# A change to a kernel

A Trainium2 kernel in raw Bass. Each change is traced through the code before it is run; then its result is given, and at the end why.

## The inputs

The reference program's inputs, by name, type and shape:

~~~text
dense_ctx: float32 [512, 16]
ids: int32 [512, 50]
tbl_0: float32 [1250, 300]
tbl_1: float32 [12500, 300]
tbl_2: float32 [1250, 300]
tbl_3: float32 [1250, 300]
tbl_4: float32 [1000, 300]
tbl_5: float32 [1000, 300]
tbl_6: float32 [1250, 300]
tbl_7: float32 [12500, 300]
tbl_8: float32 [12500, 300]
tbl_9: float32 [1250, 300]
tbl_10: float32 [1000, 300]
tbl_11: float32 [1250, 300]
tbl_12: float32 [12500, 300]
tbl_13: float32 [1000, 300]
tbl_14: float32 [1250, 300]
tbl_15: float32 [1250, 300]
tbl_16: float32 [1250, 300]
tbl_17: float32 [1250, 300]
tbl_18: float32 [1250, 300]
tbl_19: float32 [12500, 300]
tbl_20: float32 [1000, 300]
tbl_21: float32 [1000, 300]
tbl_22: float32 [1250, 300]
tbl_23: float32 [1250, 300]
tbl_24: float32 [1000, 300]
tbl_25: float32 [1000, 300]
tbl_26: float32 [1250, 300]
tbl_27: float32 [12500, 300]
tbl_28: float32 [1250, 300]
tbl_29: float32 [1000, 300]
tbl_30: float32 [1000, 300]
tbl_31: float32 [1000, 300]
tbl_32: float32 [1000, 300]
tbl_33: float32 [1000, 300]
tbl_34: float32 [1250, 300]
tbl_35: float32 [1000, 300]
tbl_36: float32 [1000, 300]
tbl_37: float32 [1250, 300]
tbl_38: float32 [1000, 300]
tbl_39: float32 [1250, 300]
tbl_40: float32 [1000, 300]
tbl_41: float32 [1000, 300]
tbl_42: float32 [1000, 300]
tbl_43: float32 [1250, 300]
tbl_44: float32 [1250, 300]
tbl_45: float32 [1250, 300]
tbl_46: float32 [1000, 300]
tbl_47: float32 [1000, 300]
tbl_48: float32 [1000, 300]
tbl_49: float32 [1000, 300]
r_label_embedding: float32 [512, 200, 300]
W_top1: float32 [216, 512]
b_top1: float32 [512]
W_top2: float32 [512, 256]
b_top2: float32 [256]
W_top3: float32 [256, 1]
L0_rec_w1: float32 [300, 8]
L0_rec_b1: float32 [8]
L0_rec_w2: float32 [8, 1]
L0_rec_w3: float32 [300, 8]
L0_rec_b3: float32 [8]
L0_rec_w4: float32 [8, 1]
L0_rec_w5: float32 [600, 300]
L0_rec_b5: float32 [300]
L0_rec_w6: float32 [300, 300]
L0_rec_b6: float32 [300]
L0_rec_w7: float32 [44850, 300]
L0_rec_b7: float32 [300]
L0_rec_w8: float32 [600, 300]
L0_rec_b8: float32 [300]
L0_rec_v: float32 [300, 4]
~~~

## The kernel

This version passes the check below. Lines that stand in the diff are not repeated here, as marked.

~~~python
from contextlib import ExitStack
import numpy as np
import concourse.bass as bass
from concourse import mybir
F32 = mybir.dt.float32
F32R = mybir.dt.float32r
I32 = mybir.dt.int32
ALU = mybir.AluOpType
ACT = mybir.ActivationFunctionType
AX = mybir.AxisListType
P = 128
B, F, E, K = 512, 50, 300, 200
T = 8
C = 4
BT = B // P
EC, ECH = 3, E // 3
CTX, H1, H2 = 16, 512, 256
KZ = K // 2
PAD = float(np.float32(-2 ** 32 + 1))
PAIRS = E * (E - 1) // 2
DG, TP = 5, 125
MIX = 2 * TP
MR = (E - MIX) // 2
TR = 2 + 2 * DG
ROUNDS = E // 2 // DG
TLAST = TR - 1
HD = E + E // 2
REP = HD - MIX
assert MR * DG == TP and ROUNDS * DG * 2 == E
TH = TR // 2
GF = 10
FG = F // GF
GR = 8
DR = 5
JR = 2
# ... lines 36 to 42 stand in the diff
    if k < 2:
        return k, None
    return (2, k - 2) if k < 2 + DG else (3, (k - 1 - DG) % DG)
def pair_order():
    p = np.arange(TP)
    row = np.stack([MIX + MR * k + p // DG if k < 2 else TP * (block(k)[0] - 2) + p for k in range(TR)])
    shift = np.stack([p % DG if k < 2 else 0 * p + block(k)[1] for k in range(TR)])
    step = DG * (1 + np.arange(ROUNDS))[:, None, None]
    i, j, n = (row + shift) + 0 * step, row + step, row + 0 * step
    there = (step - shift < E // 2) | (n < TP) | (n >= E - (E // 2 - TP))
    return i % E, j % E, there
def build(nc, a, out):
    with ExitStack() as ctx:
        def sb(name, shape, dt=F32):
            return ctx.enter_context(nc.sbuf_tensor(name, shape, dt))
        def pb(name, shape):
            return ctx.enter_context(nc.psum_tensor(name, shape, F32))
        def sem(name):
            return ctx.enter_context(nc.semaphore(name))
        stream = sb("stream", [P, GR, GF * E])
        vi, vj = (stream[:, FG, n * ROUNDS * TR * C:(n + 1) * ROUNDS * TR * C]
                  .rearrange("p (n c) -> p n c", c=C) for n in range(2))
        raw = sb("raw", [P, 2, TH * E])
# ... lines 66 to 74 stand in the diff
        flat = first[:, :, :].rearrange("p t n -> p (t n)")
        taken = [0]
        def part(n):
            taken[0] += n
            assert taken[0] <= TR * B
            return slice(taken[0] - n, taken[0])
        diag = flat[:, part(DR * 2 * P)].rearrange("p (r a n) -> p r a n", r=DR, a=2)
# ... lines 82 to 88 stand in the diff
        ctxT = flat[0:CTX, part(B)]
        wt2 = flat[:, part(4 * H2)].rearrange("p (c n) -> p c n", c=4)
        wt3, bt1, bt2 = flat[:, part(2)], flat[:, part(4)], flat[:, part(2)]
        f7s = flat[:, part(E)]
        f7T = flat[0:ECH, part(EC * P)].rearrange("p (c b) -> p c b", c=EC)
        zT = flat[0:KZ, part(2 * P)].rearrange("p (c b) -> p c b", c=2)
        h1T = flat[:, part(4 * P)].rearrange("p (c b) -> p c b", c=4)
        h2T = flat[:, part(2 * P)].rearrange("p (c b) -> p c b", c=2)
        y_sb = flat[0:1, part(B)]
        z, o8 = flat[:, part(K)], flat[:, part(E)]
        second = sb("second", [P, 4, B])
# ... lines 100 to 106 stand in the diff
        ones = sb("ones", [1, P])
        ids = sb("ids", [P, BT, F], I32)
        sa = sb("sa", [P, 2, F])
        es = sb("es", [P, 2, F])
        pr = sb("pr", [P, 2, 2, F])
        absum = sb("absum", [P, F])
        padded = sb("padded", [P, F], I32)
        padrow = sb("padrow", [P, F])
        nmax = sb("nmax", [P, 2])
        psum_ = sb("psum_", [P, 2])
# ... lines 117 to 124 stand in the diff
        s_wa = sem("w5_w6_w8_loaded")
        s_top = sem("top_weights_loaded")
        s_gat = [sem(f"gathered_{n}") for n in range(GR)]
        s_raw = [sem(f"w7_loaded_{s}") for s in range(2)]
        s_wh = sem("w7_high_ready")
        s_wl = sem("w7_low_ready")
        s_lab = [sem(f"labels_loaded_{s}") for s in range(LR)]
        s_ident = sem("ident_ready")
        s_wsp = sem("score_weights_summed")
        s_wsc = sem("score_weights_ready")
        s_g = sem("g_ready")
        s_gp = sem("g_product_ready")
        s_jf = sem("junk_free")
        s_ajf = sem("act_junk_free")
        s_df = sem("diag_free")
        s_sc = sem("scores_ready")
        s_e1 = sem("score_exp_ready")
        s_ab = sem("abs_ready")
        s_ms = sem("mask_steps")
        s_mx = sem("max_ready")
        s_p = sem("softmax_exp_ready")
        s_rd = sem("rden_ready")
        s_d = [sem("diag1_ready"), sem("diag2_ready")]
        s_pool = sem("pools_summed")
        s_te = sem("tail_evacuated")
        s_tp = sem("tail_products")
        s_hw = sem("h_written")
        s_fi = [sem(f"first_factors_loaded_{n}") for n in range(4)]
        s_se = [sem(f"second_factors_loaded_{n}") for n in range(4)]
        s_cr = sem("cross_ready")
        s_crh = sem("cross_high_ready")
        s_cl = sem("cross_low_ready")
        s_cf = sem("cross_free")
        s_ch = sem("chain_products")
        s_che = sem("chain_evacuated")
        s_o8 = sem("o8_summed")
        s_o8t = sem("o8_taken")
        s_lu = sem("labels_used")
        s_z = sem("z_ready")
        s_zt = sem("z_taken")
        s_ml = sem("tower_products")
        s_mle = sem("tower_evacuated")
        s_out = sem("out_written")
# ... lines 168 to 180 stand in the diff
        def _(sp):
            sp.dma_start(ids[:, :, :], a["ids"].rearrange("(t p) f -> p t f", p=P)).then_inc(s_ids, 16)
            sp.dma_start(w12, a["w24"]).then_inc(s_pre, 16)
            sp.dma_start(wsw, a["w13"]).then_inc(s_pre, 16)
            sp.dma_start(vi, a["vi"]).then_inc(s_v, 16)
            sp.dma_start(vj, a["vj"]).then_inc(s_v, 16)
            sp.dma_start(w5, a["w5"].rearrange("(c p) e -> p c e", p=ECH)).then_inc(s_wa, 16)
            sp.dma_start(w6, a["w6"].rearrange("(c p) e -> p c e", p=ECH)).then_inc(s_wa, 16)
            sp.dma_start(w8[:, :, :], a["w8"].rearrange("(c p) e -> p c e", p=ECH)).then_inc(s_wa, 16)
            for n, name in enumerate(("b5", "b6", "b7", "b8")):
                sp.dma_start(brow[0:1, n, :], a[name].rearrange("(o e) -> o e", o=1)).then_inc(s_wa, 16)
            sp.dma_start(raw[:, 0, :], a["w7"][0, 0]).then_inc(s_raw[0], 16)
            def copies(ap):
# ... lines 194 to 200 stand in the diff
                at = E - MIX
                sp.dma_start(h_copies[0:at, :, bs], copies(hT[ECH - at:ECH, 2, :])).then_inc(s_hw, 16)
                sp.dma_start(h_copies[at:at + ECH, :, bs], copies(hT[:, 0, :])).then_inc(s_hw, 16)
                sp.dma_start(h_copies[at + ECH:REP, :, bs], copies(hT[0:REP - at - ECH, 1, :])).then_inc(s_hw, 16)
            def second_factors(r, n):
                if n < 2:
                    src = h_copies[bass.ds(DG * r + DG + MR * n, MR), :, :].rearrange("r a b -> (r a) b")
# ... lines 208 to 231 stand in the diff
                sp.dma_start(raw[:, s, :], src).then_inc(s_raw[s], 16)
            def round_loads(r, more):
                sp.wait_ge(s_cr, TR * (r - 1) + 2)
                second_factors(r, 0)
                second_factors(r, 1)
                w7_half(r, 1)
                sp.wait_ge(s_cr, TR * (r - 1) + 2 + DG)
                second_factors(r, 2)
                if more:
                    w7_half(r + 1, 0)
# ... lines 242 to 253 stand in the diff
            sp.dma_start(ctxT, a["ctxT"]).then_inc(s_top, 16)
            sp.dma_start(wt2, a["wt2"].rearrange("(c p) n -> p c n", p=P)).then_inc(s_top, 16)
# ... lines 256 to 267 stand in the diff
        def _(pool):
            pool.memset(ident[:, :], 0.0).then_inc(s_ident, 1)
            pool.memset(ones[:, :], 1.0).then_inc(s_ident, 1)
            pool.wait_ge(s_ident, 2)
            pool.affine_select(out=ident[:, :], in_=ident[:, :], compare_op=ALU.not_equal, fill=1.0, base=0,
                               pattern=[[-1, P]], channel_multiplier=1).then_inc(s_ident, 1)
            pool.wait_ge(s_ids, 16)
            for t in range(BT):
                for f in range(F):
                    slot, _ = group(t, f // GF)
                    if f % GF == 0:
                        n = FG * t + f // GF
                        if n == FG:
                            pool.wait_ge(s_g, 1)
                        if n >= GR:
                            pool.wait_ge(s_df, GF * (n - GR + 1) + DR)
                    at = f % GF * E
                    pool.indirect_dma_start(stream[:, slot, at:at + E], None, a[f"tbl_{f}"],
                                            bass.IndirectOffsetOnAxis(ids[:, t, f:f + 1], 0)).then_inc(s_gat[slot], 16)
            with pool.Fori(0, ROUNDS) as r:
                for s in range(2):
                    pool.wait_ge(s_wh, 2 * r + s + 1)
                    pool.tensor_tensor(w7l[:, s, :], raw[:, s, :], w7h[:, s, :].bitcast(F32), ALU.subtract)\
                        .then_inc(s_wl, 1)
        @engines.vector
        def _(dve):
            dve.memset(padrow[:, :], PAD).then_inc(s_jf, JR)
            dve.wait_ge(s_v, 32)
            dve.tensor_tensor(vi, vi, vj, ALU.mult).then_inc(s_gp, 1)
            dve.wait_ge(s_gp, 1)
            dve.tensor_reduce(g[:, :], vi, AX.X, ALU.add).then_inc(s_g, 1)
            dve.wait_ge(s_wsp, 1)
            for n in range(2):
                dve.tensor_copy(wsc[:, n, :], acc[:, n, 0:E + 1]).then_inc(s_wsc, 1)
            dve.wait_ge(s_wsc, 2)
            def score(t, grp, i, j):
                slot, _ = group(t, grp)
                f = DR * i + j
                for s in range(2):
                    dve.wait_ge(s_jf, scored(t) + 2 * (GF * grp + f) + s + 1)
# ... lines 308 to 314 stand in the diff
                dve.wait_ge(s_e1, 2 * (t + 1))
                for s in range(2):
                    dve.copy_predicated(es[:, s, :], padded[:, :], padrow[:, :]).then_inc(s_ms, 1)
                dve.wait_ge(s_ms, 4 * t + 3)
# ... lines 319 to 348 stand in the diff
                    if isinstance(r, int) and r == 0:
                        dve.wait_ge(s_fi[place], 16 * (1 if k < 2 else DG))
                    dve.wait_ge(s_se[place], 16 * (r + 1))
                if not (isinstance(r, int) and r == 0 and k < XB):
                    dve.wait_ge(s_cl, n - XB + 1)
                dve.scalar_tensor_tensor(xp[0:TP, k % XB, :], first[0:TP, k, :], g[0:TP, bass.ds(n, 1)],
                                         second[0:TP, place, :], ALU.mult, ALU.mult).then_inc(s_cr, 1)
            def low(r, k):
                n = TR * r + k
                dve.wait_ge(s_crh, n + 1)
                dve.tensor_tensor(crossl[0:TP, k % CR, :], xp[0:TP, k % XB, :], crossh[0:TP, k % CR, :].bitcast(F32),
                                  ALU.subtract).then_inc(s_cl, 1)
            dve.wait_ge(s_te, STEPS * BT)
            for k in range(TR):
                cross(0, k)
                if k >= AHEAD:
                    low(0, k - AHEAD)
            with dve.Fori(1, ROUNDS - 1) as r:
                for k in range(TR):
                    cross(r, k)
                    low(r if k >= AHEAD else r - 1, (k - AHEAD) % TR)
            for k in range(TLAST):
                cross(ROUNDS - 1, k)
                low(ROUNDS - 1 if k >= AHEAD else ROUNDS - 2, (k - AHEAD) % TR)
            for k in range(TLAST - AHEAD, TLAST):
                low(ROUNDS - 1, k)
            with dve.Fori(0, BT // 2) as h:
                for c in range(2 * LC):
                    if c % LC == 0:
# ... lines 378 to 391 stand in the diff
        def _(act):
            act.wait_ge(s_wsc, 2)
            def absum_of(t, grp, i, j):
                slot, _ = group(t, grp)
                f = DR * i + j
# ... lines 397 to 408 stand in the diff
                                   accum_out=psum_[:, s:s + 1]).then_inc(s_p, 1)
                act.wait_ge(s_p, 2 * (t + 1))
            def chunks(ap):
                return ap.rearrange("p (c b) -> p c b", b=P)
            def tail(t, n):
                if n:
                    act.wait_ge(s_tp, (STEPS - 1) * t + n)
                if n == 0:
                    act.wait_ge(s_pool, t + 1)
                    act.wait_ge(s_rd, t + 1)
                    for s in range(2):
# ... lines 420 to 465 stand in the diff
                act.wait_ge(s_raw[s], 16 * (r + 1))
                if not (isinstance(r, int) and r == 0):
                    act.wait_ge(s_cf, TR * r + TH * (s - 1) + CR)
                act.activation(w7h[:, s, :], raw[:, s, :], ACT.Copy).then_inc(s_wh, 1)
            def cross_high(r, k):
                n = TR * r + k
                act.wait_ge(s_cr, n + 1)
                act.wait_ge(s_cf, n + 1)
                act.activation(crossh[0:TP, k % CR, :], xp[0:TP, k % XB, :], ACT.Copy).then_inc(s_crh, 1)
            def round_(r, tiles, more):
                for k in range(tiles):
                    cross_high(r, k)
                    if k == 2:
                        high(r, 1)
                    if k == 8 and more:
                        high(r + 1, 0)
            high(0, 0)
            round_(0, TR, True)
# ... lines 484 to 514 stand in the diff
            for n in range(2):
                ins = pe.matmul(acc[:, n, 0:E + 1], w12[:, n, :], wsw[:, n, :], start=True, stop=True)
            ins.then_inc(s_wsp, 1)
            pe.wait_ge(s_ident, 3)
            pe.wait_ge(s_wa, 16 * 7)
            pe.wait_ge(s_wsc, 2)
            pe.nop().then_inc(s_df, DR)
            pe.nop().then_inc(s_cf, CR)
            pe.nop().then_inc(s_ajf, 1)
            pe.nop().then_inc(s_zt, 1)
            def weighted(t, grp, i, j, start, stop):
                slot, _ = group(t, grp)
                f = DR * i + j
                for s in range(2):
                    pe.wait_ge(s_d[s], F * t + GF * grp + f + 1)
                    ins = pe.matmul(acc[:, 2 * (t % 2) + s, 0:E], diag[:, j, s, :], stream[:, slot, bass.ds(f * E, E)],
                                    start=start, stop=stop, skip_group_check=True)
                ins.then_inc(s_df, 1)
            def tail(t, n):
                pe.wait_ge(s_te, STEPS * t + n)
                if n == 1:
                    for s in range(2):
# ... lines 537 to 553 stand in the diff
                    slot, count = group(t, grp)
                    pe.wait_ge(s_gat[slot], count)
                    if grp in (0, FG - 1):
                        for f in range(GF):
                            weighted(t, grp, f // DR, f % DR, grp == 0 and f == 0, grp > 0 and f == GF - 1)
                    else:
# ... lines 560 to 574 stand in the diff
                if k % TH == 0:
                    pe.wait_ge(s_wl, 2 * r + k // TH + 1)
                pe.wait_ge(s_cl, TR * r + k + 1)
                s, cols = k // TH, slice(k % TH * E, (k % TH + 1) * E)
                for t in range(BT):
                    bs = slice(t * P, (t + 1) * P)
                    for left, right in ((crossh, w7h), (crossh, w7l), (crossl, w7h)):
                        ins = pe.matmul(acc[:, t, 0:E], left[0:TP, k % CR, bs], right[0:TP, s, cols],
                                        start=False, stop=last and left is crossl, skip_group_check=True)
                ins.then_inc(s_cf, 1)
            with pe.Fori(0, ROUNDS - 1) as r:
                for k in range(TR):
# ... lines 587 to 634 stand in the diff
    lo, hi = np.minimum(i, j), np.maximum(i, j)
    grid = np.full((ROUNDS, TR, P), PAIRS)
    grid[:, :, 0:TP] = np.where(there, lo * (2 * E - 1 - lo) // 2 + hi - lo - 1, PAIRS)
    w7 = np.concatenate([f["L0_rec_w7"], np.zeros((1, E), np.float32)])
    d = {f"tbl_{n}": f[f"tbl_{n}"] for n in range(F)}
    halves = grid.reshape(ROUNDS, 2, TH, P).transpose(0, 1, 3, 2)
    d["w7"] = w7[halves].reshape(ROUNDS, 2, P, TH * E)
    v = np.concatenate([f["L0_rec_v"], np.zeros((1, C), np.float32)])
    for name, n in (("vi", i), ("vj", j)):
        at = np.full((ROUNDS, TR, P), E)
        at[:, :, 0:TP] = np.where(there, n, E)
        d[name] = np.ascontiguousarray(v[at.reshape(ROUNDS * TR, P).T])
    d["ids"] = f["ids"]
    d["w13"] = np.stack([np.concatenate([f[f"L0_rec_w{n}"].T, f[f"L0_rec_b{n}"][:, None]], 1) for n in (1, 3)], 1)
    d["w24"] = np.stack([np.repeat(f[f"L0_rec_w{n}"], P, 1) for n in (2, 4)], 1)
    for n in (5, 6, 8):
        d[f"w{n}"] = f[f"L0_rec_w{n}"]
    for n in (5, 6, 7, 8):
        d[f"b{n}"] = f[f"L0_rec_b{n}"]
    d["lab"] = f["r_label_embedding"].reshape(BT, P, LC, LK * E).transpose(0, 2, 1, 3).reshape(BT * LC, P, LK * E)
    d["wt1"], d["wt2"] = f["W_top1"], f["W_top2"]
    d["wt3"] = np.ascontiguousarray(f["W_top3"].reshape(2, P).T)
    d["bt1"] = np.ascontiguousarray(f["b_top1"].reshape(4, P).T)
    d["bt2"] = np.ascontiguousarray(f["b_top2"].reshape(2, P).T)
    d["ctxT"] = np.ascontiguousarray(f["dense_ctx"].T)
    return {k: np.ascontiguousarray(x) for k, x in d.items()}
def kernel(**inputs):
    import concourse.bacc as bacc
    from concourse.bass_utils import run_bass_kernel_spmd
    nc = bacc.Bacc("TRN2", target_bir_lowering=False, num_devices=1)
    arrays = layout({k: np.asarray(v) for k, v in inputs.items()})
    aps = {k: nc.dram_tensor(f"in_{k}", v.shape, mybir.dt.from_np(v.dtype), kind="ExternalInput").ap()
           for k, v in arrays.items()}
    out = nc.dram_tensor("out_y", (B, 1), F32, kind="ExternalOutput").ap()
    build(nc, aps, out)
    r = run_bass_kernel_spmd(nc, [{f"in_{k}": v for k, v in arrays.items()}], core_ids=[0])
    return r.results[0]["out_y"]
~~~

## The check

Each version is built for the chip and then run in the instruction-level simulator with its race detector on. The run must end, and the outputs must be finite and agree with the reference within bounds. A version can fail by a data race, a semaphore race, a deadlock, NaN or inf, wrong values, a read of memory that it has not written, or a refusal by the build. The simulator fills memory that was never written with NaN and refuses most reads of bytes that still belong to an earlier tile.

## Change 1, to the kernel above

~~~diff
--- before.py
+++ after.py
@@ -36,7 +36,7 @@
 XB = 4
 CR = 4
 LK = 10
-LR = 8
+LR = 10
 LC = K // LK
 assert TR % XB == 0 and TR % CR == 0 and (2 * LC) % LR == 0 and LK == GF and GF == 2 * DR and DR * 2 % JR == 0
 def block(k):
@@ -66,9 +66,8 @@
         w7h = sb("w7h", [P, 2, TH * E], F32R)
         w7l = sb("w7l", [P, 2, TH * E], F32R)
         q_sb = raw[:, 1, 0:2 * E].rearrange("p (a e) -> p a e", a=2)
-        f6s, h_sb = q_sb[:, 0, :], q_sb[:, 1, :]
         qT = raw[0:ECH, 1, 2 * E:2 * E + 2 * EC * P].rearrange("p (c b) -> p c b", c=2 * EC)
-        hT, f6T = qT[:, 0:EC, :], qT[:, EC:2 * EC, :]
+        hT = raw[0:ECH, 1, 2 * E + 2 * EC * P:2 * E + 3 * EC * P].rearrange("p (c b) -> p c b", c=EC)
         w12 = raw[0:T, 1, 0:2 * P].rearrange("p (a n) -> p a n", a=2)
         wsw = raw[0:T, 1, 2 * P:2 * P + 2 * (E + 1)].rearrange("p (a n) -> p a n", a=2)
         first = sb("first", [P, TR, B])
@@ -82,7 +81,7 @@
         wsc = flat[:, part(2 * (E + 1))].rearrange("p (a n) -> p a n", a=2)
         junk = flat[:, part(JR * E)].rearrange("p (r e) -> p r e", r=JR)
         w5 = flat[0:ECH, part(2 * EC * E)].rearrange("p (c e) -> p c e", c=2 * EC)
-        w6 = flat[0:ECH, part(EC * E)].rearrange("p (c e) -> p c e", c=EC)
+        w6 = flat[0:ECH, TR * B - EC * E:TR * B].rearrange("p (c e) -> p c e", c=EC)
         taken[0] = 0
         wt1 = flat[0:KZ, part(2 * H1)].rearrange("p (c n) -> p c n", c=2)
         wt1c = flat[0:CTX, part(H1)]
@@ -100,7 +99,7 @@
         crossh = sb("crossh", [P, CR, B], F32R)
         crossl = sb("crossl", [P, CR, B], F32R)
         w8 = sb("w8", [ECH, 2 * EC, E])
-        o6 = sb("o6", [P, BT, E])
+        f6T = sb("f6T", [ECH, EC, B])
         g = sb("g", [P, ROUNDS * TR])
         ident = sb("ident", [P, P])
         brow = sb("brow", [1, 4, E])
@@ -117,8 +116,7 @@
         rden = sb("rden", [P, 2, 2])
         acc = pb("acc", [P, BT, 512])
         xp = pb("xp", [P, XB, 512])
-        po8 = xp[:, XB - 1, :]
-        ajunk = po8[:, 0:E]
+        ajunk = xp[:, XB - 1, 0:E]
         s_ids = sem("ids_loaded")
         s_pre = sem("pool_weights_loaded")
         s_v = sem("v_loaded")
@@ -168,13 +166,19 @@
         h_plain = nc.dram_tensor("h_plain", (HD, B), F32, kind="Internal").ap()
         h_copies = nc.dram_tensor("h_copies", (REP, DG, B), F32, kind="Internal").ap()
         engines = ctx.enter_context(nc.Block())
+        def labels(n):
+            if n < GR:
+                return stream[:, n, :]
+            return (raw if n == GR else raw)[:, :, :].rearrange("p s n -> p (s n)")[:, 0:LK * E]
         def scored(t):
             return 2 * F * t
         def group(t, n):
             n = FG * t + n
             return n % GR, 16 * GF * (n // GR + 1)
         HWRITES = 6
-        STEPS = 7
+        STEPS = 4
+        TSTEPS = 5
+        TOPS = 7
         CHUNKS = BT * LC
         AHEAD = 2
         @engines.sync
@@ -194,7 +198,7 @@
                 return ap.unsqueeze(1).broadcast_to([ap.shape[0], DG, ap.shape[1]])
             for t in range(BT):
                 bs = slice(t * P, (t + 1) * P)
-                sp.wait_ge(s_te, STEPS * t + 4)
+                sp.wait_ge(s_te, STEPS * t + 3)
                 sp.dma_start(h_plain[0:E, bs].rearrange("(c p) b -> p c b", p=ECH), hT).then_inc(s_hw, 16)
                 sp.dma_start(h_plain[E:E + ECH, bs], hT[:, 0, :]).then_inc(s_hw, 16)
                 sp.dma_start(h_plain[E + ECH:HD, bs], hT[0:HD - E - ECH, 1, :]).then_inc(s_hw, 16)
@@ -208,24 +212,25 @@
                 else:
                     src = h_plain[bass.ds(DG * r + DG + TP * (n - 2), TP), :]
                 sp.dma_start(second[0:TP, n, :], src).then_inc(s_se[n], 16)
-            def first_factors(k):
+            def first_factors(k, count=1):
                 n, shift = block(k)
                 if k < 2:
                     src = bass.AP(h_plain.tensor, (MIX + MR * k) * B, [[B, MR], [B, DG], [1, B]])
+                    sp.dma_start(first[0:TP, k, :], src).then_inc(s_fi[n], 16)
                 else:
-                    src = h_plain[TP * (n - 2) + shift:TP * (n - 1) + shift, :]
-                sp.dma_start(first[0:TP, k, :], src).then_inc(s_fi[n], 16)
+                    src = bass.AP(h_plain.tensor, (TP * (n - 2) + shift) * B, [[B, TP], [B, count], [1, B]])
+                    sp.dma_start(first[0:TP, k:k + count, :], src).then_inc(s_fi[n], 16)
             sp.wait_ge(s_hw, 16 * HWRITES * BT)
-            sp.wait_ge(s_tp, (STEPS - 1) * (BT - 1) + 4)
-            for n, k in ((0, 0), (1, 1), (2, 2)):
+            for n in range(2):
+                first_factors(n)
                 second_factors(0, n)
-                first_factors(k)
+            first_factors(2, DG)
+            second_factors(0, 2)
             sp.wait_ge(s_te, STEPS * BT)
             sp.dma_start(raw[:, 1, :], a["w7"][0, 1]).then_inc(s_raw[1], 16)
-            for k in range(3, TR):
-                first_factors(k)
-                if k == DG:
-                    second_factors(0, 3)
+            first_factors(2 + DG, DG - 1)
+            first_factors(TR - 1)
+            second_factors(0, 3)
             def w7_half(r, s):
                 sp.wait_ge(s_wl, 2 * r + s - 1)
                 src = a["w7"][r, s] if isinstance(r, int) else a["w7"][bass.ds(r, 1), s, :, :].rearrange("r p n -> (r p) n")
@@ -242,12 +247,14 @@
                 sp.wait_ge(s_cr, TR * r)
                 second_factors(r, 3)
             w7_half(1, 0)
-            for r in range(1, LR + 1):
+            for r in range(1, GR + 1):
                 round_loads(r, True)
-                sp.dma_start(stream[:, r - 1, :], a["lab"][r - 1]).then_inc(s_lab[r - 1], 16)
-            with sp.Fori(LR + 1, ROUNDS - 1) as r:
+                sp.dma_start(labels(r - 1), a["lab"][r - 1]).then_inc(s_lab[r - 1], 16)
+            with sp.Fori(GR + 1, ROUNDS - 1) as r:
                 round_loads(r, True)
             round_loads(ROUNDS - 1, False)
+            sp.wait_ge(s_wl, 2 * ROUNDS)
+            sp.dma_start(labels(GR), a["lab"][GR]).then_inc(s_lab[GR], 16)
             sp.wait_ge(s_cr, TR * (ROUNDS - 1) + TLAST)
             sp.dma_start(wt1, a["wt1"][0:K, :].rearrange("(c p) n -> p c n", p=KZ)).then_inc(s_top, 16)
             sp.dma_start(wt1c, a["wt1"][K:K + CTX, :]).then_inc(s_top, 16)
@@ -256,12 +263,14 @@
             sp.dma_start(wt3, a["wt3"]).then_inc(s_top, 16)
             sp.dma_start(bt1, a["bt1"]).then_inc(s_top, 16)
             sp.dma_start(bt2, a["bt2"]).then_inc(s_top, 16)
+            sp.wait_ge(s_cf, TR * (ROUNDS - 1) + TLAST + CR)
+            sp.dma_start(labels(GR + 1), a["lab"][GR + 1]).then_inc(s_lab[GR + 1], 16)
             with sp.Fori(1, CHUNKS // LR) as r:
                 for s in range(LR):
                     sp.wait_ge(s_lu, LR * (r - 1) + s + 1)
-                    sp.dma_start(stream[:, s, :], a["lab"][bass.ds(LR * r + s, 1), :, :].rearrange("c p n -> (c p) n"))\
+                    sp.dma_start(labels(s), a["lab"][bass.ds(LR * r + s, 1), :, :].rearrange("c p n -> (c p) n"))\
                       .then_inc(s_lab[s], 16)
-            sp.wait_ge(s_mle, 4 * BT)
+            sp.wait_ge(s_mle, TSTEPS * BT)
             sp.dma_start(out.rearrange("b o -> o b"), y_sb).then_inc(s_out, 16)
             sp.wait_ge(s_out, 16)
         @engines.gpsimd
@@ -308,7 +317,7 @@
                     dve.scalar_tensor_tensor(junk[:, s, :], stream[:, slot, bass.ds(f * E, E)], 1.0,
                                              wsc[:, s, 0:E], ALU.mult, ALU.mult,
                                              accum_out=sa[:, s, bass.ds(GF * grp + f, 1)]).then_inc(s_jf, 1)
-            def softmax(t):
+            def maximum(t):
                 dve.wait_ge(s_ab, t + 1)
                 dve.tensor_scalar(padded[:, :], absum[:, :], 0.0, None, ALU.is_equal).then_inc(s_ms, 1)
                 dve.wait_ge(s_ms, 4 * t + 1)
@@ -319,30 +328,43 @@
                 dve.tensor_reduce(nmax[:, :], es[:, :, :], AX.X, ALU.max).then_inc(s_ms, 1)
                 dve.wait_ge(s_ms, 4 * t + 4)
                 dve.tensor_scalar(nmax[:, :], nmax[:, :], -1.0, None, ALU.mult).then_inc(s_mx, 1)
+            def denominator(t):
                 dve.wait_ge(s_p, 2 * (t + 1))
                 dve.reciprocal(rden[:, t % 2, :], psum_[:, :]).then_inc(s_rd, 1)
-            for t in range(-1, BT):
+            for grp in range(FG):
+                slot, count = group(0, grp)
+                dve.wait_ge(s_gat[slot], count)
+                with dve.Fori(0, 2) as i:
+                    for j in range(DR):
+                        score(0, grp, i, j)
+            maximum(0)
+            denominator(0)
+            dve.wait_ge(s_ident, 3)
+            def first_diag(t, grp, i, j):
+                f = GF * grp + DR * i + j
+                dve.wait_ge(s_df, F * t + f + 1)
+                dve.tensor_scalar(diag[:, j, 0, :], ident[:, :], pr[:, t % 2, 0, bass.ds(f, 1)], None,
+                                  ALU.mult).then_inc(s_d[0], 1)
+            for t in range(BT):
                 for grp in range(FG):
                     if t + 1 < BT:
                         slot, count = group(t + 1, grp)
                         dve.wait_ge(s_gat[slot], count)
-                    if t < 0:
+                    if t + 1 == BT or grp + 1 < FG:
                         with dve.Fori(0, 2) as i:
                             for j in range(DR):
-                                score(0, grp, i, j)
+                                first_diag(t, grp, i, j)
+                                if t + 1 < BT:
+                                    score(t + 1, grp, i, j)
                         continue
-                    if t == 0:
-                        dve.wait_ge(s_ident, 3)
-                    with dve.Fori(0, 2) as i:
-                        for j in range(DR):
-                            f = GF * grp + DR * i + j
-                            dve.wait_ge(s_df, F * t + f + 1)
-                            dve.tensor_scalar(diag[:, j, 0, :], ident[:, :], pr[:, t % 2, 0, bass.ds(f, 1)], None,
-                                              ALU.mult).then_inc(s_d[0], 1)
-                            if t + 1 < BT:
-                                score(t + 1, grp, i, j)
-                if t + 1 < BT:
-                    softmax(t + 1)
+                    for f in range(GF):
+                        first_diag(t, grp, f // DR, f % DR)
+                        if f < DR:
+                            score(t + 1, grp, 0, 2 * f)
+                            score(t + 1, grp, 0, 2 * f + 1)
+                        if f == DR:
+                            maximum(t + 1)
+                    denominator(t + 1)
             def cross(r, k):
                 n, place = TR * r + k, block(k)[0]
                 if k in (0, 1, 2, 2 + DG):
@@ -378,14 +400,13 @@
                         t = 2 * h + c // LC
                         dve.wait_ge(s_o8, t + 1)
                         dve.wait_ge(s_zt, t + 1)
-                        dve.tensor_tensor(o8[:, :], po8[:, 0:E], o6[:, bass.ds(t, 1), :].rearrange("p t e -> p (t e)"),
-                                          ALU.add).then_inc(s_o8t, 1)
+                        dve.tensor_copy(o8, acc[:, bass.ds(t, 1), 0:E].rearrange("p t e -> p (t e)")).then_inc(s_o8t, 1)
                         dve.wait_ge(s_o8t, t + 1)
                     dve.wait_ge(s_lab[c % LR], 16 * (2 * LC // LR * h + c // LR + 1))
                     for k in range(LK):
-                        sl = stream[:, c % LR, k * E:(k + 1) * E]
+                        sl = labels(c % LR)[:, k * E:(k + 1) * E]
                         col = c % LC * LK + k
-                        ins = dve.tensor_tensor_reduce(sl, sl, o8[:, :], 1.0, 0.0, ALU.mult, ALU.add,
+                        ins = dve.tensor_tensor_reduce(sl, sl, o8, 1.0, 0.0, ALU.mult, ALU.add,
                                                        z[:, col:col + 1])
                     ins.then_inc(s_lu, 1)
         @engines.scalar
@@ -397,12 +418,13 @@
                 act.wait_ge(s_ajf, F * t + GF * grp + f + 1)
                 act.activation(ajunk, stream[:, slot, bass.ds(f * E, E)], ACT.Abs,
                                accum_out=absum[:, bass.ds(GF * grp + f, 1)]).then_inc(s_ajf, 1)
-            def softmax(t):
+            def exponentials(t):
                 act.wait_ge(s_ajf, F * (t + 1) + 1)
                 act.nop().then_inc(s_ab, 1)
                 act.wait_ge(s_jf, scored(t + 1) + JR)
                 for s in range(2):
                     act.activation(es[:, s, :], sa[:, s, :], ACT.Exp, bias=wsc[:, s, E:E + 1]).then_inc(s_e1, 1)
+            def softmax(t):
                 act.wait_ge(s_mx, t + 1)
                 for s in range(2):
                     act.activation(pr[:, t % 2, s, :], es[:, s, :], ACT.Exp, bias=nmax[:, s:s + 1],
@@ -420,46 +442,55 @@
                         ins = act.activation(q_sb[:, s, :], acc[:, 2 * (t % 2) + s, 0:E], ACT.Copy,
                                              scale=rden[:, t % 2, s:s + 1])
                 elif n == 1:
-                    if t:
-                        act.wait_ge(s_hw, 16 * HWRITES * t)
                     for s in range(2):
                         ins = act.activation(qT[:, EC * s:EC * (s + 1), :], chunks(xp[0:ECH, s, 0:EC * P]), ACT.Copy)
                 elif n == 2:
-                    ins = act.activation(h_sb, xp[:, 2, 0:E], ACT.Copy)
+                    if t:
+                        act.wait_ge(s_hw, 16 * HWRITES * t)
+                    ins = act.activation(hT, chunks(xp[0:ECH, 2, 0:EC * P]), ACT.Copy)
                 elif n == 3:
-                    ins = act.activation(hT, chunks(xp[0:ECH, 0, 0:EC * P]), ACT.Copy)
-                elif n == 4:
-                    ins = act.activation(f6s, xp[:, 1, 0:E], ACT.Copy)
-                elif n == 5:
-                    ins = act.activation(f6T, chunks(xp[0:ECH, 0, 0:EC * P]), ACT.Copy)
-                elif n == 6:
-                    ins = act.activation(o6[:, t, :], xp[:, 2, 0:E], ACT.Copy)
+                    ins = act.activation(f6T[:, :, t * P:(t + 1) * P], chunks(xp[0:ECH, 1, 0:EC * P]), ACT.Copy)
                 ins.then_inc(s_te, 1)
-            for t in range(-1, BT):
+            def second_diag(t, grp, i, j):
+                f = GF * grp + DR * i + j
+                act.wait_ge(s_df, F * t + f + 1)
+                act.activation(diag[:, j, 1, :], ident[:, :], ACT.Copy,
+                               scale=pr[:, t % 2, 1, bass.ds(f, 1)]).then_inc(s_d[1], 1)
+            for grp in range(FG):
+                slot, count = group(0, grp)
+                act.wait_ge(s_gat[slot], count)
+                with act.Fori(0, 2) as i:
+                    for j in range(DR):
+                        absum_of(0, grp, i, j)
+            exponentials(0)
+            softmax(0)
+            act.wait_ge(s_ident, 3)
+            for t in range(BT):
                 if t >= 1:
                     tail(t - 1, 0)
                 for grp in range(FG):
                     if t + 1 < BT:
                         slot, count = group(t + 1, grp)
                         act.wait_ge(s_gat[slot], count)
-                        if t >= 0:
-                            act.wait_ge(s_ms, 4 * (t + 1))
-                    with act.Fori(0, 2) as i:
-                        for j in range(DR):
-                            f = GF * grp + DR * i + j
-                            if t >= 0:
-                                act.wait_ge(s_df, F * t + f + 1)
-                                act.wait_ge(s_ident, 3)
-                                act.activation(diag[:, j, 1, :], ident[:, :], ACT.Copy,
-                                               scale=pr[:, t % 2, 1, bass.ds(f, 1)]).then_inc(s_d[1], 1)
-                            if t + 1 < BT:
-                                absum_of(t + 1, grp, i, j)
-                    if t >= 1:
+                        act.wait_ge(s_ms, 4 * (t + 1))
+                    if t + 1 == BT or grp + 1 < FG:
+                        with act.Fori(0, 2) as i:
+                            for j in range(DR):
+                                second_diag(t, grp, i, j)
+                                if t + 1 < BT:
+                                    absum_of(t + 1, grp, i, j)
+                    else:
+                        for f in range(GF):
+                            if f == DR:
+                                exponentials(t + 1)
+                            if f == DR + 3:
+                                softmax(t + 1)
+                            second_diag(t, grp, f // DR, f % DR)
+                            if f < DR:
+                                absum_of(t + 1, grp, 0, 2 * f)
+                                absum_of(t + 1, grp, 0, 2 * f + 1)
+                    if t >= 1 and grp + 1 < STEPS:
                         tail(t - 1, grp + 1)
-                if t >= 1:
-                    tail(t - 1, FG + 1)
-                if t + 1 < BT:
-                    softmax(t + 1)
             for n in range(STEPS):
                 tail(BT - 1, n)
             def high(r, s):
@@ -484,31 +515,28 @@
             with act.Fori(1, ROUNDS - 1) as r:
                 round_(r, TR, True)
             round_(ROUNDS - 1, TLAST, False)
-            def chain(t):
-                act.activation(f7s, acc[:, bass.ds(t, 1), 0:E].rearrange("p t e -> p (t e)"), ACT.Copy).then_inc(s_che, 1)
+            act.wait_ge(s_cf, TR * (ROUNDS - 1) + TLAST + CR)
+            for t in range(BT):
+                if t:
+                    act.wait_ge(s_o8, t)
+                act.activation(f7s, acc[:, t, 0:E], ACT.Copy).then_inc(s_che, 1)
                 act.wait_ge(s_ch, t + 1)
-                act.activation(f7T, chunks(xp[0:ECH, 0, 0:EC * P]), ACT.Copy).then_inc(s_che, 1)
-            def tower(t):
-                act.wait_ge(s_ml, 4 * t + 1)
-                act.activation(zT, chunks(xp[0:KZ, 0, 0:2 * P]), ACT.Copy).then_inc(s_mle, 1)
-                act.wait_ge(s_top, 16 * 7)
-                act.wait_ge(s_ml, 4 * t + 2)
+                act.activation(f7T, chunks(xp[0:ECH, XB - 1, 0:EC * P]), ACT.Copy).then_inc(s_che, 1)
+            act.wait_ge(s_top, 16 * TOPS)
+            with act.Fori(0, BT) as t:
+                for c in range(2):
+                    act.wait_ge(s_ml, TSTEPS * t + c + 1)
+                    act.activation(zT[:, c, :], xp[0:KZ, 0, c * P:(c + 1) * P], ACT.Copy).then_inc(s_mle, 1)
+                act.wait_ge(s_ml, TSTEPS * t + 3)
                 for m in range(4):
                     ins = act.activation(h1T[:, m, :], xp[:, 1, m * P:(m + 1) * P], ACT.Relu, bias=bt1[:, m:m + 1])
                 ins.then_inc(s_mle, 1)
-                act.wait_ge(s_ml, 4 * t + 3)
+                act.wait_ge(s_ml, TSTEPS * t + 4)
                 for m in range(2):
                     ins = act.activation(h2T[:, m, :], xp[:, 2, m * P:(m + 1) * P], ACT.Relu, bias=bt2[:, m:m + 1])
                 ins.then_inc(s_mle, 1)
-                act.wait_ge(s_ml, 4 * t + 4)
-                act.activation(y_sb[:, bass.ds(t * P, P)], xp[0:1, 0, 0:P], ACT.Copy).then_inc(s_mle, 1)
-            act.wait_ge(s_cf, TR * (ROUNDS - 1) + TLAST + CR)
-            chain(0)
-            with act.Fori(0, BT - 1) as t:
-                act.wait_ge(s_o8, t + 1)
-                chain(t + 1)
-                tower(t)
-            tower(BT - 1)
+                act.wait_ge(s_ml, TSTEPS * t + 5)
+                act.activation(y_sb[:, bass.ds(t * P, P)], xp[0:1, 3, 0:P], ACT.Copy).then_inc(s_mle, 1)
         @engines.tensor
         def _(pe):
             pe.wait_ge(s_pre, 32)
@@ -537,17 +565,13 @@
                         for c in range(EC):
                             ins = pe.transpose(xp[0:ECH, s, c * P:(c + 1) * P], q_sb[:, s, c * ECH:(c + 1) * ECH],
                                                ident[:, :])
-                elif n in (3, 5):
-                    src = h_sb if n == 3 else f6s
-                    for c in range(EC):
-                        ins = pe.transpose(xp[0:ECH, 0, c * P:(c + 1) * P], src[:, c * ECH:(c + 1) * ECH], ident[:, :])
                 else:
-                    bank, row, left, right = {2: (2, 0, qT, w5), 4: (1, 1, hT, w6), 6: (2, 3, f6T, w8)}[n]
-                    count = 2 * EC if n == 2 else EC
-                    pe.matmul(xp[:, bank, 0:E], ones[:, :], brow[:, row, :], start=True, stop=False)
-                    for c in range(count):
-                        ins = pe.matmul(xp[:, bank, 0:E], left[:, c, :], right[:, c, :], start=False,
-                                        stop=c == count - 1)
+                    bank, row, left, right, count = (2, 0, w5, qT, 2 * EC) if n == 2 else (1, 1, w6, hT, EC)
+                    for m in range(EC):
+                        ms, to = slice(m * ECH, (m + 1) * ECH), xp[0:ECH, bank, m * P:(m + 1) * P]
+                        pe.matmul(to, brow[:, row, ms], ones[:, :], start=True, stop=False)
+                        for c in range(count):
+                            ins = pe.matmul(to, left[:, c, ms], right[:, c, :], start=False, stop=c == count - 1)
                 ins.then_inc(s_tp, 1)
             for t in range(BT):
                 for grp in range(FG):
@@ -560,15 +584,12 @@
                         with pe.Fori(0, 2) as i:
                             for j in range(DR):
                                 weighted(t, grp, i, j, False, False)
-                    if t >= 1:
+                    if t >= 1 and grp + 1 < STEPS:
                         tail(t - 1, grp + 1)
                 pe.wait_ge(s_df, F * (t + 1) + DR)
                 pe.nop().then_inc(s_pool, 1)
-                if t >= 1:
-                    tail(t - 1, STEPS - 1)
             for n in range(1, STEPS):
                 tail(BT - 1, n)
-            pe.wait_ge(s_te, STEPS * BT)
             for t in range(BT):
                 pe.matmul(acc[:, t, 0:E], ones[:, :], brow[:, 2, :], start=True, stop=False, skip_group_check=True)
             def multiply(r, k, last=False):
@@ -587,48 +608,50 @@
                     multiply(r, k)
             for k in range(TLAST):
                 multiply(ROUNDS - 1, k, last=k + 1 == TLAST)
-            def chain(t):
+            for t in range(BT):
                 pe.wait_ge(s_che, 2 * t + 1)
                 for c in range(EC):
-                    ins = pe.transpose(xp[0:ECH, 0, c * P:(c + 1) * P], f7s[:, c * ECH:(c + 1) * ECH], ident[:, :])
+                    ins = pe.transpose(xp[0:ECH, XB - 1, c * P:(c + 1) * P], f7s[:, c * ECH:(c + 1) * ECH], ident[:, :])
                 ins.then_inc(s_ch, 1)
+                pe.matmul(acc[:, t, 0:E], ones[:, :], brow[:, 3, :], start=True, stop=False, skip_group_check=True)
+                for c in range(EC):
+                    pe.matmul(acc[:, t, 0:E], f6T[:, c, t * P:(t + 1) * P], w8[:, c, :], start=False, stop=False,
+                              skip_group_check=True)
                 pe.wait_ge(s_che, 2 * t + 2)
-                if not isinstance(t, int):
-                    pe.wait_ge(s_o8t, t)
                 for c in range(EC):
-                    ins = pe.matmul(po8[:, 0:E], f7T[:, c, :], w8[:, EC + c, :], start=c == 0, stop=c == EC - 1)
+                    ins = pe.matmul(acc[:, t, 0:E], f7T[:, c, :], w8[:, EC + c, :], start=False, stop=c == EC - 1,
+                                    skip_group_check=True)
                 ins.then_inc(s_o8, 1)
-            def tower(t):
-                pe.wait_ge(s_lu, LC * (t + 1))
+            pe.wait_ge(s_top, 16 * TOPS)
+            with pe.Fori(0, BT) as t:
                 for c in range(2):
-                    ins = pe.transpose(xp[0:KZ, 0, c * P:(c + 1) * P], z[:, c * KZ:(c + 1) * KZ], ident[:, :])
+                    pe.wait_ge(s_lu, LC * t + (c + 1) * LC // 2)
+                    pe.transpose(xp[0:KZ, 0, c * P:(c + 1) * P], z[:, c * KZ:(c + 1) * KZ], ident[:, :]).then_inc(s_ml, 1)
+                    if c == 0:
+                        for m in range(4):
+                            ms = slice(m * P, (m + 1) * P)
+                            pe.matmul(xp[:, 1, ms], wt1c[:, ms], ctxT[:, bass.ds(t * P, P)], start=m == 0, stop=False,
+                                      skip_group_check=True)
+                    else:
+                        pe.wait_ge(s_ml, TSTEPS * t + 2)
+                        pe.nop().then_inc(s_zt, 1)
+                    pe.wait_ge(s_mle, TSTEPS * t + c + 1)
+                    for m in range(4):
+                        ms = slice(m * P, (m + 1) * P)
+                        ins = pe.matmul(xp[:, 1, ms], wt1[:, c, ms], zT[:, c, :], start=False, stop=c == 1,
+                                        skip_group_check=True)
                 ins.then_inc(s_ml, 1)
-                pe.wait_ge(s_ml, 4 * t + 1)
-                pe.nop().then_inc(s_zt, 1)
-                pe.wait_ge(s_mle, 4 * t + 1)
-                pe.wait_ge(s_top, 16 * 7)
-                for m in range(4):
-                    ms = slice(m * P, (m + 1) * P)
-                    for c in range(2):
-                        pe.matmul(xp[:, 1, ms], wt1[:, c, ms], zT[:, c, :], start=c == 0, stop=False)
-                    ins = pe.matmul(xp[:, 1, ms], wt1c[:, ms], ctxT[:, bass.ds(t * P, P)], start=False, stop=True)
-                ins.then_inc(s_ml, 1)
-                pe.wait_ge(s_mle, 4 * t + 2)
+                pe.wait_ge(s_mle, TSTEPS * t + 3)
                 for m in range(2):
                     for c in range(4):
                         ins = pe.matmul(xp[:, 2, m * P:(m + 1) * P], wt2[:, c, m * P:(m + 1) * P], h1T[:, c, :],
                                         start=c == 0, stop=c == 3)
                 ins.then_inc(s_ml, 1)
-                pe.wait_ge(s_mle, 4 * t + 3)
+                pe.wait_ge(s_mle, TSTEPS * t + 4)
                 for c in range(2):
-                    ins = pe.matmul(xp[0:1, 0, 0:P], wt3[:, c:c + 1], h2T[:, c, :], start=c == 0, stop=c == 1)
+                    ins = pe.matmul(xp[0:1, 3, 0:P], wt3[:, c:c + 1], h2T[:, c, :], start=c == 0, stop=c == 1)
                 ins.then_inc(s_ml, 1)
-                pe.wait_ge(s_mle, 4 * t + 4)
-            chain(0)
-            with pe.Fori(0, BT - 1) as t:
-                chain(t + 1)
-                tower(t)
-            tower(BT - 1)
+                pe.wait_ge(s_mle, TSTEPS * t + 5)
 def layout(inputs):
     f = {k: np.ascontiguousarray(v) for k, v in inputs.items()}
     i, j, there = pair_order()
~~~

### Trace

1. The hunks, in order.
   - LR goes from 8 to 10.
   - f6s, h_sb and qT's shared use go; hT gets its own columns of `raw[:, 1]`.
   - w6 moves to the last 900 columns of `flat`.
   - o6 becomes `f6T` [100, 3, 512]; po8 goes, and ajunk stays in xp bank 3.
   - `labels(n)` is added; STEPS becomes 4, with TSTEPS 5 and TOPS 7.
   - SP waits `s_te` at step 3 before writing h.
   - `first_factors(k, count)` loads several tiles in one DMA, with its order changed.
   - Label slots 8 and 9 are loaded into `labels(GR)` and `labels(GR + 1)`.
   - DVE and ACT: the softmax is split and spread through the last group.
   - ACT and PE: the tail produces hT and f6T directly; the chain accumulates in acc; the tower has five steps.

2. Sizes. DG=5, TP=125, MIX=250, MR=25, TR=12, ROUNDS=30, TH=6. In `flat` (6144 columns) diag takes 0..1280, wsc to 1882, junk to 2482, w5 to 4282; w6 is at 5244..6144. No overlap. hT lies at 1368..1752 of 1800, after q_sb (0..600) and qT (600..1368).

3. Does SBUF still fit? Bytes per partition: stream 96000, raw, w7h and w7l 43200, first 24576, second 8192, crossh and crossl 16384, w8 7200, f6T 6144, g 1440, ident 512, brow 4800, ones 512, ids 800, sa 400, es 400, pr 800, absum, padded and padrow 600, nmax, psum_ and rden 32. The sum is 211992. The Trainium skill gives about 208 KiB usable. It fits by about 800 bytes; PSUM is unchanged at 4 + 4 banks.

4. Softmax spread over the last group. Could ACT and DVE block each other? For t=0, grp=4, DVE issues first_diag 0..4 with scores 0..9, then first_diag(5), then `maximum(1)`. first_diag(5) needs `s_df` 46, that is 41 products plus the initial 5; these need second_diag up to f=40, which ACT issues at f=0 of this group. ACT's `exponentials(1)` at f=5 waits for s_jf, whose scores DVE issues by f=4. `maximum` then waits for s_ab and s_e1, both from exponentials. ACT's `softmax(1)` at f=8 waits for s_mx, which DVE gives before first_diag(6). `denominator(1)` waits for s_p after first_diag(9); softmax(1) precedes ACT's second_diag(8), so PE can go on. No cycle.

5. The tail. n=1 writes xp banks 0 and 1, n=2 bank 2, n=3 bank 1. PE waits `s_te >= 4t + n`, so n=3 follows the evacuation of bank 1 at n=1. ACT's hT write at t waits `s_hw >= 96 t`, so the earlier h stores are done; PE's earlier reads of hT are behind the s_tp that ACT awaited. In each hT matmul `to` is [100, 128], brow's slice [1, 100] and ones [1, 128], which are consistent. Each m group finishes before the next start; the Trainium skill's PSUM page says a start clears bits and not data, so finished columns keep their values. This holds.

6. Early loads into `first`. Before `s_te >= 16`, SP writes tiles 0..6, columns 0..3584. Do old readers of diag, wsc, junk or w5 remain? SP has passed s_hw 384, which needs `s_te >= 15`, ACT's evacuation of tail(3, 2). PE issued all weighted products and the w5 products before that, and PE matmuls complete in program order. DVE's last scores were waited on through s_jf by the exponentials. w6 lies in tiles 10 and 11, loaded after s_te 16. Ordered.

7. Counts of `s_fi`. The old code called first_factors(k) for each k, one increment of 16 each. The new lines are
   `first_factors(2, DG)` and, inside, `sp.dma_start(first[0:TP, k:k + count, :], src).then_inc(s_fi[n], 16)`.
   By block(): k=0 gives place 0, k=1 place 1, k=2 place 2 with shift 0; k=7 gives (3, 1); k=11 gives (3, 0). So the totals over the whole run are s_fi[0]=16, s_fi[1]=16, s_fi[2]=16, s_fi[3]=16+16=32.

8. What does the consumer ask for? The line in `cross`, which the diff leaves as it was, reads
   `dve.wait_ge(s_fi[place], 16 * (1 if k < 2 else DG))`
   under `if k in (0, 1, 2, 2 + DG)` and r == 0. At k=0 and k=1 it asks for 16 and passes. At k=2 it asks for s_fi[2] >= 80. Could any later call raise it? The remaining calls are first_factors(7, 4) and first_factors(11), both place 3. One DMA raises the semaphore by its stated 16 however many tiles it moves. The value stays 16.

9. The consequence. DVE issues cross(0, 0) and cross(0, 1), then stands at cross(0, 2). low(0, 0) comes after cross(0, 2), so s_cl stays 0 and PE's `multiply(0, 0)` stands at `s_cl >= 1`. ACT makes crossh for k=0 and 1 and stops at `s_cr >= 3`. SP's round_loads(1) waits `s_cr >= 2` and then `s_cr >= 7`, where it stops. Pool runs out of s_wh. Every engine is then held, on any schedule. At k=7 there would be a second stop, 32 against 80.

10. Labels, further on. `(raw if n == GR else raw)[:, :, :]` returns raw for both slot 8 and slot 9. SP loads slot 8 after `s_wl >= 60` and slot 9 after s_cf, with no wait on s_lab[8] or on s_lu between them: two DMAs write the same 3000 columns, and slot 9 can overwrite labels that DVE has not read. That would be a data race, but the lines lie past the stop of step 9.

11. Chain and tower, briefly. The chain's start on acc bank t follows `s_che >= 2t + 1`, so f7s has been taken; o8 is read after s_o8. In the tower, xp bank 1 gets start only at m=0 with c=0; later m columns find clear bits and overwrite. TSTEPS=5 matches five increments on each side, and s_top gets 7 loads. These agree.

12. Weighing. Two faults stand: s_fi[2] is awaited at 80 but reaches only 16, in round 0, and the two label slots share raw, much later. The first is certain on every schedule and stops DVE before any label load, and the earlier phases trace as ordered. The forecast is a hang at cross(0, 2).

Verdict before the run: it deadlocks (chance of passing: 2 in 100).

### Result

The version deadlocked.

~~~text
DeadlockException: Deadlock detected!
simulate(): machine quiescent with 30 timeline(s) still parked — deadlock:
  core 0 I-10025: parked on SemWait { wait: SyncWait { sync_type: semaphore, id: 158, ant_name: Some("cross_low_ready"), wait_mode: sem_ge_reg, wait_value: None, wait_reg: Some("PE_tmp_10022") }, receive_overhead_ns: 29 }
  core 0 I-1044: parked on SemWait { wait: SyncWait { sync_type: semaphore, id: 115, ant_name: Some("w7_high_ready"), wait_mode: sem_ge_reg, wait_value: None, wait_reg: Some("Pool_tmp_1041") }, receive_overhead_ns: 35 }
  core 0 I-111: parked on SemWait { wait: SyncWait { sync_type: semaphore, id: 116, ant_name: Some("w7_low_ready"), wait_mode: sem_ge_imm, wait_value: Some(2), wait_reg: None }, receive_overhead_ns: 0 }
  core 0 I-4755: parked on SemWait { wait: 
~~~

## Trying a fix

Steps 7 to 9 found it: `cross(0, 2)` asks `s_fi[2]` for 80 while the grouped load gives 16. That starves `cross_low_ready` (PE), `w7_high_ready` (Pool) and `w7_low_ready` at 2 (likely SP). Step 10's shared `raw` also needs a cure.

~~~diff
--- before.py
+++ after.py
@@ -170,5 +170,6 @@
             if n < GR:
                 return stream[:, n, :]
-            return (raw if n == GR else raw)[:, :, :].rearrange("p s n -> p (s n)")[:, 0:LK * E]
+            ap = raw[:, :, :] if n == GR else w7h[:, :, :].bitcast(F32)
+            return ap.rearrange("p s n -> p (s n)")[:, 0:LK * E]
         def scored(t):
             return 2 * F * t
@@ -370,5 +371,5 @@
                 if k in (0, 1, 2, 2 + DG):
                     if isinstance(r, int) and r == 0:
-                        dve.wait_ge(s_fi[place], 16 * (1 if k < 2 else DG))
+                        dve.wait_ge(s_fi[place], 16 * (1 if k < 2 + DG else 2))
                     dve.wait_ge(s_se[place], 16 * (r + 1))
                 if not (isinstance(r, int) and r == 0 and k < XB):
~~~

`cross` now awaits 16, 16, 16 and 32, exactly what the grouped loads supply, so the rounds can start. Label slot 9 moves to `w7h`: its 3600 columns hold 3000, and the existing `s_cf` wait follows the last product that reads it. No space is added. The main risk is a build refusal of plain F32 writes into a tensor that matmuls read as F32R; a further fault behind the first hang is the other. Chance of passing: 72 in 100.

The patched version was refused by the build.

~~~text
DOES NOT COMPILE: [INTERNAL_ERROR] [NCC_INLA001] Unhandled exception with message: === BIR verification failed ===
Reason: Instruction output is consumed by FP32r matmult I-10025 but is not rounded to FP32r
Instruction: I-293
Opcode: DMACopy
Instruction Source: (DMACopy: I-293)Source Kernel "kernel:"File "kernel.py",line 268
Output index: 0
Argument AP:
Access Pattern: [[3600,128],[1,3000]]
Offset: 0
Memory Location: {w7h}@SB<0,126912>(128x14400)#Internal DebugInfo: <w7h||[128, 2, 1800]>
~~~

### A second try, on top of the first

The simulator never ran: the build refused the first try's second edit, and its `s_fi` edit is untested. The message says that DMACopy I-293 writes 3000 columns of `w7h` unrounded while FP32r matmult I-10025 consumes that tensor. `w7l` feeds the same matmuls, so it would likely be refused too. The bytes per partition in step 3 leave about 800, too few for 12000, and `raw`, with 3600 columns, holds one slot. So slots 8 and 9 have to take turns in `raw`. With chunks counted from 0, chunk 9 may land once chunk 8 is used, at `s_lu` 9. In pass r, slot 8 needs chunk 10r - 1 used, a count of 10r; slot 9 needs chunk 10r + 8 used, a count of 10r + 9. The printed wait gives 10r - 1 and 10r. Waits on SP supply this without F32R memory or another tensor.

~~~diff
--- before.py
+++ after.py
@@ -170,6 +170,5 @@
             if n < GR:
                 return stream[:, n, :]
-            ap = raw[:, :, :] if n == GR else w7h[:, :, :].bitcast(F32)
-            return ap.rearrange("p s n -> p (s n)")[:, 0:LK * E]
+            return raw[:, :, :].rearrange("p s n -> p (s n)")[:, 0:LK * E]
         def scored(t):
             return 2 * F * t
@@ -266,8 +265,10 @@
             sp.dma_start(bt2, a["bt2"]).then_inc(s_top, 16)
             sp.wait_ge(s_cf, TR * (ROUNDS - 1) + TLAST + CR)
+            sp.wait_ge(s_lu, GR + 1)
             sp.dma_start(labels(GR + 1), a["lab"][GR + 1]).then_inc(s_lab[GR + 1], 16)
             with sp.Fori(1, CHUNKS // LR) as r:
                 for s in range(LR):
-                    sp.wait_ge(s_lu, LR * (r - 1) + s + 1)
+                    used = {GR: LR, GR + 1: LR + GR + 1}.get(s, s + 1)
+                    sp.wait_ge(s_lu, LR * (r - 1) + used)
                     sp.dma_start(labels(s), a["lab"][bass.ds(LR * r + s, 1), :, :].rearrange("c p n -> (c p) n"))\
                       .then_inc(s_lab[s], 16)
~~~

The FP32r refusal goes, since no label load touches `w7h`. Each reuse of `raw` now follows DVE's last use of it. SP's wait for 10r + 9 needs only chunks up to 10r + 8, all loaded before, so no cycle arises; the last such count is 79 of 80. The corrected `s_fi` counts remain. The remaining risk is a fault in the rounds, chain or tower. Chance of passing: 84 in 100.

The patched version passed the check.

The pass confirms the `s_fi` counts and the `raw` waits together; neither was run alone, and the patched version was not run on a chip. Both faults are cured, but loading chunk 9 of a pass no longer overlaps using chunk 8. "have to take turns in `raw`" is too strong: moving `wt1` and `wt2` to `second`, `y_sb` to `raw`'s last 600 columns and `o8` to `g` leaves 3204 F32 columns of `first`.

## Why change 1 failed

The deciding rule is the code's own semaphore arithmetic: a wait may ask no more than all the increments of its semaphore add up to, here those of its DMAs. The Trainium skill's DMA page adds that the full increment of 16 marks all data landed. Before the change, each tile had its own DMA, so places 2 and 3 each totalled 80, as the wait asked. A chip would hang too, since nothing else raises `s_fi[2]` (not run).

The labels need a second rule: a load into a buffer must follow the last use of what it overwrites, under whichever slot number that was loaded. Before the change, `LR = 8` gave every slot its own part of `stream`, and the `s_lu` wait of the same slot was enough. The refused build shows a third: the output of the DMA that loads labels from `a["lab"]` into `w7h`, which an FP32r matmul reads, must be rounded to FP32r, so a `bitcast(F32)` of `w7h` cannot serve as a label buffer.

The trace in hindsight. The forecast was right. Steps 7 and 8 decided it: `s_fi[2]` totals 16 against a wait for 80.

Step 9 is false in one place: "waits `s_cr >= 2` and then `s_cr >= 7`, where it stops". Between those waits `round_loads(1)` calls `w7_half(1, 1)`, which waits `s_wl >= 2`; with `s_wl` at 1, SP stops there, as I-111 fits.

Step 3's total, 211992 bytes, recounts correctly, and the build let the kernel through. The failing version stopped before the labels, so step 10's race was not run. The patched version keeps both slots in `raw` and orders them with `s_lu`, and it ran through the labels and passed.

To carry over. When several DMAs on one semaphore are merged into one, recount the total increments and compare them with every wait on that semaphore, including waits in lines the change leaves alone. When two slots share one buffer, make each load wait for the last use of the other slot.
